# A change to a kernel

A Trainium2 kernel in raw Bass. Each change is traced through the code before it is run; then its result is given, and at the end why.

## The inputs

From the reference program:

~~~python
kernel_name = 'mk_hybrid_d1_jaxref_r8_c2da5f'
~~~

The reference program's inputs, by name, type and shape:

~~~text
L0_attn_a_x: float32 [16, 512, 128]
L0_attn_a_ln0_w: float32 [128]
L0_attn_a_ln0_b: float32 [128]
L0_attn_a_ln1_w: float32 [4, 128]
L0_attn_a_ln1_b: float32 [4, 128]
L0_attn_a_ln2_w: float32 [4, 128]
L0_attn_a_ln2_b: float32 [4, 128]
L0_attn_a_time_decay: float32 [4, 128]
L0_attn_a_time_first: float32 [4, 128]
L0_attn_a_tmk: float32 [4, 128]
L0_attn_a_tmv: float32 [4, 128]
L0_attn_a_tmr: float32 [4, 128]
L0_attn_a_Wk: float32 [4, 128, 128]
L0_attn_a_Wv: float32 [4, 128, 128]
L0_attn_a_Wr: float32 [4, 128, 128]
L0_attn_a_Wo: float32 [4, 128, 128]
L0_attn_a_cmk: float32 [4, 128]
L0_attn_a_cmr: float32 [4, 128]
L0_attn_a_Wck: float32 [4, 512, 128]
L0_attn_a_Wcv: float32 [4, 128, 512]
L0_attn_a_Wcr: float32 [4, 128, 128]
L0_attn_b_w_qkv: float32 [192, 128]
L0_attn_b_w_out: float32 [128, 64]
L0_attn_b_b_out: float32 [128]
L0_ffn_w_gate: float32 [352, 128]
L0_ffn_w_up: float32 [352, 128]
L0_ffn_w_down: float32 [128, 352]
~~~

## The kernel

This version passes the check below. Parts that the changes do not touch are left out, as marked.

~~~python
from contextlib import ExitStack
import concourse.bass as bass
from concourse import mybir
F32 = mybir.dt.float32
U32 = mybir.dt.uint32
I32 = mybir.dt.int32
ALU = mybir.AluOpType
ACT = mybir.ActivationFunctionType
AX = mybir.AxisListType.X
L, NB, T, C, F, I, D = 4, 16, 512, 128, 512, 352, 64
NT = T // 128
NR = L * NB
EPS = 1e-5
JUST_OVER_1 = 1.0 + 2.0 ** -22
SIXTH_UP, LEAST_UP = JUST_OVER_1 / 6.0, JUST_OVER_1 * 1e-12
# ... lines 16 to 23 stand in the diff
Q_G, Q_U, Q_D, NQ = 0, 384, 768, 1120
KC = [(0, 128), (128, 128), (256, 96)]
Q_AT = 58
FFN_AT = NR + 5
LN2_LAG = 6
# ... lines 29 to 31 left out
class Waits:
    def __init__(self, engine):
        self.engine, self.seen = engine, {}
    def wait_ge(self, semaphore, value):
        if value > self.seen.get(semaphore, 0):
            self.seen[semaphore] = value
            self.engine.wait_ge(semaphore, value)
class Steps:
    def __init__(self, semaphore):
        self.semaphore, self.n = semaphore, 0
    def next(self):
        self.n += 1
        return self.semaphore, 1
    def so_far(self):
        return self.semaphore, self.n
class Bank:
    def __init__(self, ap):
        self.ap, self.until = ap, (None, 0)
    def hand_over(self, semaphore, value):
        before, self.until = self.until, (semaphore, value)
        return before
def hybrid_program(nc, x_in, weights, vecs, rows, fp4w, qkv, wout, mask, ident, out):
    ctx = ExitStack()
    with ctx:
        def sb(name, shape, dt=F32):
            return ctx.enter_context(nc.sbuf_tensor(name, shape, dt))
        def ring(name, n, shape):
            return [sb(f"{name}{k}", shape) for k in range(n)]
        def sem(name):
            return ctx.enter_context(nc.semaphore("s_" + name))
        class Norm:
            def __init__(self, name, size, lag=0, beside=None):
                self.size, self.lag = size, lag
                self.stats, self.z = sem(name + "_stats"), sem(name + "_z")
                if beside:
                    self.nr, self.st2, self.rs2, at = beside.nr, beside.st2, beside.rs2, NT
                else:
                    self.nr, at = sem(name + "_nr"), 0
                    self.st2, self.rs2 = ring(name + "_st", size, [128, 2 * NT, 3]), ring(name + "_rs", size, [128, 3, 2 * NT])
                self.st, self.rs = [k[:, at:at + NT, :] for k in self.st2], [k[:, :, at:at + NT] for k in self.rs2]
# ... lines 72 to 78 left out
        capt, now = sb("capt", [128, L]), sb("now", [128, L])
# ... lines 80 to 89 left out
        mhalf = sb("mhalf", [128, 2 * NT])
        ps = ctx.enter_context(nc.psum_tensor("ps", [128, 8, 512], F32))
        bank = [Bank(ps[:, k, :]) for k in range(8)]
        bT, bK, bV, bO, bF0, bF1, bR, bKV = bank
        pT, pK, pV, pO, pF0, pF1, pR, pKV = [k.ap for k in bank]
        bT2, pT2 = bT, pT
        z1, z2 = ring("z1", 2, [128, T]), ring("z2", 2, [128, T])
# ... lines 97 to 106 stand in the diff
        big = sb("big", [128, 4, T])
# ... lines 108 to 114 stand in the diff
        lent_T, lent_O, lent_V, lent_X, lent_Y, lent_M = {}, {}, {}, {}, {}, {}
        az, ax, av = z2, xc, sr
        WE = big[:, 0:2, :].rearrange("p a (k c) -> p (a k) c", k=4)
        P, PT = [kf[1], big], [kf[2], kf[0]]
        bS, pS, bY, pY = [bF0, bF1, bR, bF0], [pF0, pF1, pR, pF0], [bT, bO, bT, bO], [pT, pO, pT, pO]
        xi = ring("xi", 2, [128, T])
        iz = xi
        xsc = ring("xsc", 2, [128, 2, 32])
        hsc, ham = ring("hsc", 2, [128, 2, 88]), ring("ham", 2, [128, 11, 9])
        wsc = sb("wsc", [128, 2, 70])
        sm = ring("sm", 2, [128, 3, NT])
        n_in, n_1 = Norm("in", 2), Norm("ln1", 3)
        n_2 = Norm("ln2", 3, LN2_LAG, n_1)
        n_f, n_a = Norm("ff", 2), Norm("at", 2)
        x_here = [sem(f"x_here{b}") for b in range(4)] + [sem(f"x_here{4 * b}_on") for b in range(1, 4)]
        w_here = [sem(f"w_here{l}") for l in range(L)]
# ... lines 131 to 146 stand in the diff
        sq_done = [sem("kfsq0"), sem("kfsq1")]
        cr_mm, cr_done, kv_mm, gate_done, x_done = [sem(k) for k in ("cr_mm", "cr", "kv_mm", "gate", "x")]
        q_steps, q_y, q_xq, q_turned, wg_done, wu_done, wd_done = [sem(k) for k in (
            "q_steps", "q_y", "q_xq", "q_turned", "wg", "wu", "wd")]
        aw_mm, aw_done = sem("aw_mm"), sem("aw")
        f_res, fx_am, fx_s, fx_ri, fx_y, fx_m, fx_t, fx_q, fx_xq, f_turned, fx_done = [sem(k) for k in (
            "f_res", "fx_am", "fx_s", "fx_ri", "fx_y", "fx_m", "fx_t", "fx_q", "fx_xq", "f_turned", "fx")]
        g_mm, u_mm, silu_done, hu_done, fh_am, fh_s, fh_ri = [sem(k) for k in (
            "g_mm", "u_mm", "silu", "hu", "fh_am", "fh_s", "fh_ri")]
        fh_y, fh_m, fh_t, fh_q, fh_xq = [[sem(f"{k}{half}") for half in range(2)] for k in ("fh_y", "fh_m", "fh_t", "fh_q", "fh_xq")]
        h_turned, hq_done = [[sem(f"{k}{n}") for n in range(3)] for k in ("h_turned", "hq")]
        fx_x, down_mm, f_x = sem("fx_x"), sem("down_mm"), sem("f_x")
        a_bias, a_turned, ax_done, ag_mm, av_mm, ag_done, av_done = [sem(k) for k in (
            "a_bias", "a_turned", "ax", "ag_mm", "av_mm", "ag", "av")]
        sim_mm, msk_done, amax_done, ap_done, ari_done, p_turned, pt_done, pv_mm, a_x = [sem(k) for k in (
# ... lines 162 to 164 left out
        to_toks = lambda k: row[:, k:k + 1, :].to_broadcast([128, NT, 128])
        blocks = lambda a: a.rearrange("p (k b) -> p k b", b=16)
        spread = lambda s, n: s.unsqueeze(2).to_broadcast([128, n, 16])
        w_of = lambda r, k: W[:, r // NB, k * 128:(k + 1) * 128]
        v_of = lambda r, k: vec[:, k, r // NB:r // NB + 1]
# ... lines 170 to 176 stand in the diff
            return t - FFN_AT if FFN_AT <= t < FFN_AT + NB else t - FFN2_AT + NB if FFN2_AT <= t < FFN2_AT + NB else None
        def att_job(t):
            return t - ATT_AT if ATT_AT <= t < ATT_AT + NB else None
        def vector():
            e = nc.vector
            w = Waits(e)
            def stats(g, n, src):
                w.wait_ge(g.nr, n + g.lag - g.size + 1)
                for k in range(NT // 2):
                    last = e.bn_stats(g.of(g.st, n)[:, 2 * k:2 * k + 2, :].rearrange("p a s -> p (a s)"),
                                      src[:, k * 256:(k + 1) * 256].rearrange("p (a c) -> p c a", a=2))
                last.then_inc(g.stats, 1)
            def prepare_vectors():
                w.wait_ge(small_here, 48)
                e.tensor_scalar(omt[:, :, :], vec[:, TMK:TMR + 1, :], -1.0, 1.0, ALU.mult, ALU.add).then_inc(vecs_done, 1)
                e.tensor_scalar(capt[:, :], vec[:, TF, :], -1.0, CAP, ALU.mult, ALU.add).then_inc(capt_done, 1)
                e.tensor_tensor(cw[:, :, :], vec[:, CMK:CMR + 1, :], vec[:, LN2W:LN2W + 1, :].to_broadcast([128, 2, L]), ALU.mult).then_inc(vecs_done, 1)
                e.tensor_tensor(cp[:, :, :], vec[:, CMK:CMR + 1, :], vec[:, LN2B:LN2B + 1, :].to_broadcast([128, 2, L]), ALU.mult).then_inc(vecs_done, 1)
                w.wait_ge(vecs_done, 3)
                e.tensor_tensor(cz[:, :, :], vec[:, LN2W:LN2W + 1, :].to_broadcast([128, 2, L]), cw[:, :, :], ALU.subtract).then_inc(vecs_done, 1)
                w.wait_ge(ew_done, 1)
                e.tensor_scalar(wneg[:, :], ew[:, :], -1.0, None, ALU.mult).then_inc(vecs_done, 1)
                w.wait_ge(capt_done, 1)
                e.tensor_tensor(capt[:, :], capt[:, :], ew[:, :], ALU.add).then_inc(vecs_done, 1)
                e.tensor_tensor(now[:, :], vec[:, TF, :], ew[:, :], ALU.subtract).then_inc(vecs_done, 1)
            def prepare(u):
                if u in (0, 4, 8, 12):
                    prepare_layer(u // 4)
# ... lines 205 to 211 stand in the diff
                    for k, (matrix, mix) in enumerate(((WK, TMK), (WV, TMV), (WR, TMR))):
                        e.tensor_scalar(WE[:, 2 * k, :], wk(matrix), vec[:, mix, 0:1], None, ALU.mult)
                        e.tensor_scalar(WE[:, 2 * k + 1, :], wk(matrix), omt[:, mix - TMK, 0:1], None, ALU.mult).then_inc(we_done, 1)
            def block_max(am, values):
                return e.tensor_reduce(am, values, AX, ALU.max, apply_absolute_value=True)
            def block_scale(s, am):
                return e.tensor_scalar(s, am, SIXTH_UP, LEAST_UP, ALU.mult, ALU.max)
# ... lines 219 to 227 left out
            def weights_rounded(u):
                if u == 0:
# ... lines 230 to 234 left out
                    e.tensor_scalar(qm, qm, 1.0, MAGIC, ALU.max, ALU.mult).then_inc(q_steps, 1)
                    w.wait_ge(q_steps, 5)
                    e.tensor_tensor(qt, qw, qm, ALU.add).then_inc(q_steps, 1)
                    w.wait_ge(q_steps, 6)
                    e.tensor_tensor(qt, qt, qm, ALU.subtract).then_inc(q_steps, 1)
            def init_stats(b):
                if 0 <= b < NB:
                    w.wait_ge(x_here[b if b < 4 else 3 + b // 4], 16 if b < 4 else 64)
                    stats(n_in, b, X[b])
            def init_affine(b):
                if 0 <= b < NB:
                    w.wait_ge(small_here, 48)
                    w.wait_ge(n_in.z, b + 1)
                    e.tensor_tensor(by_tok(iz[b % 2]), by_tok(iz[b % 2]), to_toks(0), ALU.mult).then_inc(in_x, 1)
                    w.wait_ge(in_x, 2 * b + 1)
                    e.tensor_tensor(by_tok(X[b]), by_tok(iz[b % 2]), to_toks(1), ALU.add).then_inc(in_x, 1)
            def bn1(r):
# ... lines 252 to 257 stand in the diff
                    w.wait_ge(dh1_done, r + 1 - EARLY)
                    e.scalar_tensor_tensor(out=xt[r % 2][:, :], in0=dh1[r % 2][:, :], scalar=v_of(r, TMK), in1=h1[r % 2][:, 0:T],
                                           op0=ALU.mult, op1=ALU.add).then_inc(xt_done, 1)
            def mix_rt(r):
                if EARLY <= r < NR:
                    w.wait_ge(r_mm, r - 2)
                    w.wait_ge(dh1_done, r + 1 - EARLY)
                    e.scalar_tensor_tensor(out=sr[r % 3][:, :], in0=dh1[r % 2][:, :], scalar=v_of(r, TMR), in1=h1[r % 2][:, 0:T],
                                           op0=ALU.mult, op1=ALU.add).then_inc(xr_done, 1)
            def mix_v(r):
                if EARLY <= r < NR:
                    w.wait_ge(v_mm, r - 1)
                    w.wait_ge(dh1_done, r + 1 - EARLY)
                    e.scalar_tensor_tensor(out=xv[r % 2][:, :], in0=dh1[r % 2][:, :], scalar=v_of(r, TMV), in1=h1[r % 2][:, 0:T],
                                           op0=ALU.mult, op1=ALU.add).then_inc(xv_done, 1)
            def scan_pp(r):
                if 0 <= r < NR:
                    w.wait_ge(vecs_done, VECS)
                    w.wait_ge(consts, PADS)
                    w.wait_ge(d_done, r - 1)
                    w.wait_ge(k_done, r + 1)
                    e.tensor_tensor_scan(pp[r % 2][:, 1:T + 1], col(wneg, r).to_broadcast([128, T]), pK[:, :], -1e38,
                                         ALU.add, ALU.max).then_inc(pp_done, 1)
            def sub_d(r):
                if 0 <= r < NR:
                    w.wait_ge(args_done, r - 1)
                    w.wait_ge(argr_done, r - 1)
# ... lines 285 to 331 stand in the diff
                    e.tensor_tensor(X[r % NB][:, :], X[r % NB][:, :], pO[:, :], ALU.add).then_inc(xa_done, 1)
            def bn2(r):
                if 0 <= r < NR:
                    w.wait_ge(xa_done, r + 1)
                    stats(n_2, r, X[r % NB])
            def mix_k(r):
                if 0 <= r < NR:
# ... lines 339 to 341 left out
                    e.scalar_tensor_tensor(out=xk[r % 2][:, :], in0=pT2[:, :], scalar=cw[:, 0, r // NB:r // NB + 1], in1=past[r % 2][:, 0, :],
                                           op0=ALU.mult, op1=ALU.add).then_inc(xm_done, 1)
            def mix_r(r):
                if 0 <= r < NR:
# ... lines 346 to 348 left out
                    e.scalar_tensor_tensor(out=xc[r % 2][:, :], in0=pT2[:, :], scalar=cw[:, 1, r // NB:r // NB + 1], in1=past[r % 2][:, 1, :],
                                           op0=ALU.mult, op1=ALU.add).then_inc(xm_done, 1)
            def gate(r):
                if 0 <= r < NR:
                    w.wait_ge(cr_done, r + 1)
                    w.wait_ge(kv_mm, r + 1)
                    e.scalar_tensor_tensor(out=cr[r % 2][:, :], in0=cr[r % 2][:, :], scalar=1.0, in1=pKV[:, :],
                                           op0=ALU.add, op1=ALU.mult).then_inc(gate_done, 1)
            def f_bn(n):
                if n in range(2 * NB):
                    w.wait_ge(f_res if n < NB else a_x, n % NB + 1)
                    stats(n_f, n, X[n % NB])
# ... lines 361 to 374 left out
            def fx_add(n):
                if n in range(2 * NB):
                    w.wait_ge(fx_m, n + 1)
                    e.scalar_tensor_tensor(out=fz[n % 3][:, 0:T], in0=pX[:, :], scalar=FLOOR, in1=fz[n % 3][:, 0:T],
                                           op0=ALU.max, op1=ALU.subtract).then_inc(fx_t, 1)
            def fx_sub(n):
                if n in range(2 * NB):
                    w.wait_ge(fx_t, n + 1)
                    e.scalar_tensor_tensor(out=fz[n % 3][:, 0:T], in0=pX[:, :], scalar=FLOOR, in1=fz[n % 3][:, 0:T],
                                           op0=ALU.max, op1=ALU.subtract).then_inc(fx_q, 1)
            def mul_up(n, j):
                if n in range(2 * NB):
# ... lines 387 to 391 left out
                    e.tensor_tensor(hh[n % 3][:, j * I:(j + 1) * I], th[i % 2][:, 0:I], pU[j % 2][:, 0:I],
                                    ALU.mult).then_inc(hu_done, 1)
# ... lines 394 to 408 left out
            def fh_add(n, k):
                if n in range(2 * NB):
                    w.wait_ge(fh_m[k], n + 1)
                    h = by_two(halves(hh[n % 3], k))
                    e.scalar_tensor_tensor(out=h, in0=pM, scalar=FLOOR, in1=h, op0=ALU.max, op1=ALU.subtract).then_inc(fh_t[k], 1)
            def fh_sub(n, k):
                if n in range(2 * NB):
                    w.wait_ge(fh_t[k], n + 1)
                    h = by_two(halves(hh[n % 3], k))
                    e.scalar_tensor_tensor(out=h, in0=pM, scalar=FLOOR, in1=h, op0=ALU.max, op1=ALU.subtract).then_inc(fh_q[k], 1)
            def a_bn(n):
                if n in range(NB):
                    w.wait_ge(f_x, n + 1)
                    stats(n_a, n, X[n])
            def a_mask(n, i):
                if n in range(NB):
# ... lines 425 to 427 left out
                    e.tensor_tensor(last, last, msk[:, :], ALU.add).then_inc(msk_done, 1)
# ... lines 429 to 438 left out
            def a_add(n):
                if n in range(NB):
# ... lines 441 to 443 left out
                    for j in range(NT):
                        last = e.scalar_tensor_tensor(
                            out=chunk(X[n], j), in0=chunk(pKV, j), scalar=sm[n % 2][:, 0, j:j + 1], in1=chunk(X[n], j),
                            op0=ALU.mult, op1=ALU.add)
                    last.then_inc(a_x, 1)
            prepare_vectors()
            for t in range(TICKS):
# ... lines 451 to 462 left out
                a_mask(att_job(t - 6), 3)
                a_max(att_job(t - 6), 3)
                a_inverse(att_job(t - 7))
                scan_pp(t - 5)
# ... lines 467 to 473 stand in the diff
                a_bn(att_job(t - 2))
                init_stats(t)
                a_add(att_job(t - 7))
# ... lines 477 to 482 stand in the diff
                mul_up(ffn_job(t - 5), 2)
                fx_scale(ffn_job(t - 2))
                mul_up(ffn_job(t - 5), 3)
                fh_sub(ffn_job(t - 6), 0)
# ... lines 487 to 490 left out
                mix_v(t - 5)
                fx_inverse(ffn_job(t - 2))
                prepare(t - 2)
                weights_rounded(t - Q_AT - 3)
# ... lines 495 to 501 stand in the diff
            e = nc.gpsimd
# ... lines 503 to 513 stand in the diff
                e.tensor_scalar(rs[:, 2, :], st[:, :, 2], scale / 128.0, eps, ALU.mult, ALU.add).then_inc(*own.next())
                e.tensor_scalar(rs[:, 1, :], st[:, :, 1], -1.0, None, ALU.mult)
                w.wait_ge(*own.so_far())
                e.tensor_tensor(rs[:, 0, :], rs[:, 2, :], mhalf[:, 0:k], ALU.pow).then_inc(*own.next())
                w.wait_ge(*own.so_far())
                e.tensor_tensor(rs[:, 1, :], rs[:, 1, :], rs[:, 0, :], ALU.mult).then_inc(done, 1)
            def rsqrt(g, n, scale=1.0, eps=EPS):
                w.wait_ge(g.z, n - g.size + 1)
                w.wait_ge(g.stats, n + 1)
                roots(g.of(g.rs, n), g.of(g.st, n), g.nr, scale, eps)
            def init_rsqrt(b):
                if 0 <= b < NB:
                    rsqrt(n_in, b, 1.0 + EPS, EPS * EPS)
            def weights_divided(u):
                if u == 0:
                    w.wait_ge(q_steps, 3)
                    e.tensor_tensor(blocks(qw), blocks(qw), spread(wsc[:, 0, :], NQ // 16), ALU.mult).then_inc(q_y, 1)
            def weights_scaled(u):
                if u == 0:
                    w.wait_ge(q_steps, 7)
                    e.tensor_tensor(blocks(qw), blocks(qt), spread(wsc[:, 1, :], NQ // 16), ALU.mult).then_inc(q_xq, 1)
# ... lines 535 to 547 stand in the diff
                for j in range(parts, NT):
                    last = e.tensor_scalar(chunk(dst, j), chunk(src, j), rs[:, 0, j:j + 1], rs[:, 1, j:j + 1], ALU.mult, ALU.add)
                last.then_inc(done, 1)
            def norm1_rest(r):
                if 0 <= r < NR:
                    w.wait_ge(turned1, r - 1)
                    normalise(n_1, r, X[r % NB], z1[r % 2], 3, z1_rest)
            def norm2_rest(r):
                if 0 <= r < NR:
                    w.wait_ge(turned2, r - 1)
                    normalise(n_2, r, X[r % NB], z2[r % 2], 2, z2_rest)
            def sub_dh1(r):
                if EARLY <= r < NR:
# ... lines 561 to 563 left out
                    w.wait_ge(h1_done, r + 1)
                    e.tensor_tensor(dh1[r % 2][:, :], h1[r % 2][:, 1:T + 1], h1[r % 2][:, 0:T], ALU.subtract).then_inc(dh1_done, 1)
            def arg_r(r):
                if 0 <= r < NR:
                    w.wait_ge(vecs_done, VECS)
# ... lines 569 to 580 stand in the diff
                    e.tensor_tensor(er[r % 2][:, :], er[r % 2][:, :], rc[r % 2][:, :], ALU.mult).then_inc(y_done, 1)
            def scaled_p(r):
                if 0 <= r < NR:
                    w.wait_ge(p_done, r + 1)
                    w.wait_ge(seed_done, r + 1)
                    e.tensor_tensor(p[r % 2][:, :], p[r % 2][:, :], rc[r % 2][:, :], ALU.mult).then_inc(ps_done, 1)
            def first_past(r):
                if 0 <= r < NR and r % NB < 2:
                    w.wait_ge(vecs_done, VECS)
                    w.wait_ge(xm_done, 2 * r - 2)
                    e.tensor_scalar(past[r % 2][:, :, 0:1], cp[:, :, r // NB:r // NB + 1], 1.0, 0.0, ALU.mult, ALU.add).then_inc(pads, 1)
            def add_xb(r):
                if 0 <= r < NR:
                    w.wait_ge(gate_done, r + 1)
                    e.tensor_tensor(X[r % NB][:, :], X[r % NB][:, :], cr[r % 2][:, :], ALU.add).then_inc(x_done, 1)
            def add_res(n):
                if n in range(NB):
                    w.wait_ge(x_done, NR - NB + n + 1)
                    w.wait_ge(xi_here[n % 2], 16 * (n // 2 + 1))
                    e.tensor_tensor(X[n][:, :], X[n][:, :], xi[n % 2][:, :], ALU.add).then_inc(f_res, 1)
# ... lines 601 to 603 left out
            def fx_divided(n):
                if n in range(2 * NB):
                    w.wait_ge(fx_ri, n + 1)
                    e.tensor_tensor(blocks(fz[n % 3][:, 0:T]), blocks(fz[n % 3][:, 0:T]), spread(xsc[n % 2][:, 0, :], 32),
                                    ALU.mult).then_inc(fx_y, 1)
            def fx_scaled(n):
                if n in range(2 * NB):
                    w.wait_ge(fx_q, n + 1)
                    e.tensor_tensor(blocks(fz[n % 3][:, 0:T]), blocks(fz[n % 3][:, 0:T]), spread(xsc[n % 2][:, 1, :], 32),
                                    ALU.mult).then_inc(fx_xq, 1)
            def fh_divided(n, k):
                if n in range(2 * NB):
                    w.wait_ge(fh_ri, n + 1)
                    h = blocks(halves(hh[n % 3], k))
                    e.tensor_tensor(h, h, spread(hsc[n % 2][:, 0, k * 44:(k + 1) * 44], 44), ALU.mult).then_inc(fh_y[k], 1)
            def fh_scaled(n, k):
                if n in range(2 * NB):
                    w.wait_ge(fh_q[k], n + 1)
                    h = blocks(halves(hh[n % 3], k))
                    e.tensor_tensor(h, h, spread(hsc[n % 2][:, 1, k * 44:(k + 1) * 44], 44), ALU.mult).then_inc(fh_xq[k], 1)
# ... lines 624 to 626 left out
            def add_bias(n):
                if n in range(NB):
                    w.wait_ge(n_a.z, n + 1)
                    e.tensor_tensor(by_tok(X[n]), by_tok(X[n]), to_toks(2), ALU.add).then_inc(a_bias, 1)
            constants()
            for t in range(TICKS):
                sub_dh1(t - 6)
                add_res(ffn_job(t + 4))
                mul_y(t - 9)
                weights_divided(t - Q_AT - 2)
                a_rsqrt(att_job(t - 5))
# ... lines 638 to 648 stand in the diff
                rsqrts(t - 4)
                norm1_rest(t - 4)
                norm2_rest(t - 10)
                init_rsqrt(t - 2)
                fh_divided(ffn_job(t - 8), 1)
                f_rsqrt(ffn_job(t - 2))
                weights_scaled(t - Q_AT - 5)
        def scalar():
            e = nc.scalar
            w = Waits(e)
            def normalise(g, n, src, dst, parts=NT):
                rs = g.of(g.rs, n)
                w.wait_ge(g.nr, n + g.lag + 1)
                for j in range(parts):
                    last = e.activation(chunk(dst, j), chunk(src, j), ACT.Identity, bias=rs[:, 1, j:j + 1],
                                        scale=rs[:, 0, j:j + 1])
                last.then_inc(g.z, 1)
            def prepare_vectors():
                w.wait_ge(small_here, 48)
                e.activation(ew[:, :], vec[:, TD, :], ACT.Exp).then_inc(ew_done, 1)
            def weights_kept():
                for n, (dst, scale, done) in enumerate(((WG, 1.0, wg_done), (WU, 1.0, wu_done))):
                    w.wait_ge(q_turned, n + 1)
                    e.activation(dst[:, :], pT[:, 0:I], ACT.Copy, scale=scale).then_inc(done, 1)
                w.wait_ge(q_turned, 3)
                for n, (o, k) in enumerate(KC):
                    last = e.activation(WD[0:k, n, :], pT[0:k, o:o + 128], ACT.Copy)
                last.then_inc(wd_done, 1)
            def folded_kept():
                w.wait_ge(aw_mm, 1)
                e.activation(AW[:, :, :], pT[:, 0:256].rearrange("p (a b) -> p a b", a=2), ACT.Copy).then_inc(aw_done, 1)
            def init_z(b):
                if 0 <= b < NB:
                    w.wait_ge(in_x, 2 * b - 2)
# ... lines 683 to 687 left out
            def norm1(r):
                if 0 <= r < NR:
                    w.wait_ge(turned1, r - 1)
                    normalise(n_1, r, X[r % NB], z1[r % 2], 3)
            def keep_h1(r):
                if 0 <= r < NR:
                    w.wait_ge(consts, PADS)
                    for early_use in (k_done, v_mm, r_mm):
# ... lines 696 to 701 left out
                    e.activation(h1[r % 2][:, 1:T + 1], pT[:, :], ACT.Identity, bias=v_of(r, LN1B),
                                 scale=v_of(r, LN1W)).then_inc(h1_done, 1)
            def tanh_r(r):
                if 0 <= r < NR:
                    w.wait_ge(*lent_V[r])
                    w.wait_ge(r_mm, r + 1)
                    e.activation(pV[:, :], pR[:, :], ACT.Tanh, scale=0.5).then_inc(sr_done, 1)
# ... lines 709 to 728 stand in the diff
                    w.wait_ge(argr_done, r + 1)
                    e.activation(er[r % 2][:, :], er[r % 2][:, :], ACT.Exp, bias=col(now, r)).then_inc(er_done, 1)
# ... lines 731 to 744 stand in the diff
                    normalise(n_2, r, X[r % NB], z2[r % 2], 2)
            def keep_past(r):
                if 0 <= r < NR:
                    w.wait_ge(vecs_done, VECS)
                    w.wait_ge(xm_done, 2 * r - 2)
                    w.wait_ge(turned2, r + 1)
                    for k in range(2):
                        last = e.activation(past[r % 2][:, k, 1:T], pT2[:, 0:T - 1], ACT.Identity, bias=v_of(r, LN2B),
                                            scale=cz[:, k, r // NB:r // NB + 1])
                    last.then_inc(past_done, 1)
            def relu(r, f):
                if 0 <= r < NR:
                    w.wait_ge(kv_mm, r - 2)
                    w.wait_ge(kf_mm[f], r + 1)
                    e.activation(kf[r % 3][:, f, :], (pF0, pF1)[f % 2][:, :], ACT.Relu).then_inc(relu_done[f], 1)
            def square(r, k):
                if 0 <= r < NR:
# ... lines 762 to 764 left out
                    e.activation(both, both, ACT.Square).then_inc(sq_done[k], 1)
            def tanh_c(r):
                if 0 <= r < NR:
                    w.wait_ge(x_done, r - 1)
                    w.wait_ge(cr_mm, r + 1)
                    e.activation(cr[r % 2][:, :], pR[:, :], ACT.Tanh, scale=0.5).then_inc(cr_done, 1)
# ... lines 771 to 779 left out
            def keep_fx(n):
                if n in range(2 * NB):
                    w.wait_ge(argr_done, NR)
                    w.wait_ge(args_done, NR)
                    w.wait_ge(u_mm, NT * n - NT)
                    w.wait_ge(f_turned, n + 1)
                    e.activation(fx[n % 2][:, :], pT[:, :], ACT.Copy).then_inc(fx_done, 1)
            def silu(n, j):
                if n in range(2 * NB):
                    i = NT * n + j
                    w.wait_ge(rwkv_done, NR)
# ... lines 791 to 793 left out
            def fx_magic(n):
                if n in range(2 * NB):
                    w.wait_ge(*lent_X[n])
                    w.wait_ge(fx_y, n + 1)
                    e.activation(pX[:, :], fz[n % 3][:, 0:T], ACT.Abs, scale=STEP).then_inc(fx_m, 1)
            def fh_magic(n, k):
                if n in range(2 * NB):
# ... lines 801 to 803 left out
                    e.activation(pM, by_two(halves(hh[n % 3], k)), ACT.Abs, scale=STEP).then_inc(fh_m[k], 1)
            def keep_hq(n, i):
                if n in range(2 * NB):
                    o, k = KC[i]
                    w.wait_ge(kv_mm, NR)
                    w.wait_ge(aa_done, NR)
                    w.wait_ge(bb_done, NR)
                    w.wait_ge(down_mm, n - 1)
                    w.wait_ge(h_turned[i], n + 1)
                    e.activation(hq[n % 2][i][0:k, :], (pT, pO, pV)[i][0:k, :], ACT.Copy).then_inc(hq_done[i], 1)
# ... lines 814 to 906 left out
        def tensor():
# ... lines 908 to 913 left out
            def weights_turned():
                w.wait_ge(q_xq, 1)
                for n, (off, done) in enumerate(((Q_G, wg_done), (Q_U, wu_done))):
                    w.wait_ge(*bT.hand_over(done, 1))
                    for o, k in KC:
                        last = e.transpose(pT[:, o:o + k], qw[0:k, off + o:off + o + 128], idn[0:k, 0:k])
                    last.then_inc(q_turned, 1)
                w.wait_ge(*bT.hand_over(wd_done, 1))
                for o, k in KC:
                    last = e.transpose(pT[0:k, o:o + 128], qw[:, Q_D + o:Q_D + o + k], idn[:, :])
                last.then_inc(q_turned, 1)
            def folded():
                w.wait_ge(att_here, 48)
                w.wait_ge(*bT.hand_over(aw_done, 1))
                e.matmul(pT[:, 0:128], wqkv[:, 0, :], wqkv[:, 1, :], start=True, stop=True)
                e.matmul(pT[:, 128:256], wqkv[:, 2, :], wo_s[:, :], start=True, stop=True).then_inc(aw_mm, 1)
# ... lines 930 to 933 left out
            def turn1(r):
                if 0 <= r < NR:
                    w.wait_ge(small_here, 48)
                    w.wait_ge(*bT.hand_over(h1_done, r + 1))
                    w.wait_ge(n_1.z, r + 1)
                    w.wait_ge(z1_rest, r + 1)
                    turn(pT, z1[r % 2], turned1)
            def keys(r):
                if 0 <= r < NR:
                    w.wait_ge(*bK.hand_over(d_done, r + 1))
                    w.wait_ge(w_here[r // NB], 16)
                    if r < EARLY:
                        w.wait_ge(we_done, 1)
                        w.wait_ge(h1_done, r + 1)
                        e.matmul(pK[:, :], WE[:, 0, :], h1[r % 2][:, 1:T + 1], start=True, stop=False)
                        e.matmul(pK[:, :], WE[:, 1, :], h1[r % 2][:, 0:T], start=False, stop=True).then_inc(k_done, 1)
                    else:
                        w.wait_ge(xt_done, r + 1 - EARLY)
# ... lines 952 to 958 stand in the diff
                        w.wait_ge(h1_done, r + 1)
                        e.matmul(pV[:, :], WE[:, 2, :], h1[r % 2][:, 1:T + 1], start=True, stop=False)
                        e.matmul(pV[:, :], WE[:, 3, :], h1[r % 2][:, 0:T], start=False, stop=True).then_inc(v_mm, 1)
                    else:
                        w.wait_ge(xv_done, r + 1 - EARLY)
                        e.matmul(pV[:, :], w_of(r, WV), xv[r % 2][:, :], start=True, stop=True).then_inc(v_mm, 1)
            def receptance(r):
                if 0 <= r < NR:
                    w.wait_ge(*bR.hand_over(sr_done, r + 1))
                    if r < EARLY:
                        w.wait_ge(we_done, 3)
                        w.wait_ge(h1_done, r + 1)
                        e.matmul(pR[:, :], WE[:, 4, :], h1[r % 2][:, 1:T + 1], start=True, stop=False)
                        e.matmul(pR[:, :], WE[:, 5, :], h1[r % 2][:, 0:T], start=False, stop=True).then_inc(r_mm, 1)
# ... lines 973 to 975 left out
            def lend_T(r):
                if 0 <= r < NR:
                    lent_T[r] = bT.hand_over(aa_done, r + 1)
            def lend_V(r):
                if 0 <= r < NR:
                    lent_V[r] = bV.hand_over(p_done, r + 1)
            def lend_O(r):
                if 0 <= r < NR:
                    lent_O[r] = bO.hand_over(rwkv_done, r + 1)
            def output(r):
                if 0 <= r < NR:
                    w.wait_ge(*bO.hand_over(xa_done, r + 1))
                    w.wait_ge(rwkv_done, r + 1)
                    w.wait_ge(w_mixed, W_OPS * (r // NB + 1))
                    for j in range(NT):
                        last = e.matmul(chunk(pO, j), chunk(rc[r % 2], j), w_of(r, WO), start=True, stop=True)
                    last.then_inc(wo_mm, 1)
            def turn2(r):
                if 0 <= r < NR:
                    w.wait_ge(*bT2.hand_over(xm_done, 2 * r + 2))
                    w.wait_ge(n_2.z, r + 1)
                    w.wait_ge(z2_rest, r + 1)
                    turn(pT2, z2[r % 2], turned2)
            def ff_keys(r, f):
                if 0 <= r < NR:
                    w.wait_ge(xm_done, 2 * r + 1)
                    w.wait_ge(*(bF0, bF1)[f % 2].hand_over(relu_done[f], r + 1))
                    e.matmul((pF0, pF1)[f % 2][:, :], w_of(r, WCK + f), xk[r % 2][:, :], start=True, stop=True).then_inc(kf_mm[f], 1)
            def ff_gate(r):
                if 0 <= r < NR:
                    w.wait_ge(*bR.hand_over(cr_done, r + 1))
# ... lines 1007 to 1010 left out
            def ff_values(r, half):
                if 0 <= r < NR:
                    if half == 0:
                        w.wait_ge(*bKV.hand_over(gate_done, r + 1))
                    w.wait_ge(sq_done[half], r + 1)
                    w.wait_ge(w_mixed, W_OPS * (r // NB + 1))
# ... lines 1017 to 1022 left out
            def f_turn(n):
                if n in range(2 * NB):
                    w.wait_ge(*bT.hand_over(fx_done, n + 1))
                    w.wait_ge(fx_xq, n + 1)
                    turn(pT, fz[n % 3], f_turned)
# ... lines 1028 to 1036 left out
            def f_gate(n, j):
                if n in range(2 * NB):
                    w.wait_ge(wg_done, 1)
                    w.wait_ge(*bG[j % 2].hand_over(silu_done, NT * n + j + 1))
                    w.wait_ge(fx_done, n + 1)
                    e.matmul(pG[j % 2][:, 0:I], chunk(fx[n % 2], j), WG[:, :], start=True, stop=True).then_inc(g_mm, 1)
            def f_up(n, j):
                if n in range(2 * NB):
                    w.wait_ge(wu_done, 1)
                    w.wait_ge(*bU[j % 2].hand_over(hu_done, NT * n + j + 1))
# ... lines 1047 to 1217 left out
~~~

## The check

Each version is built for the chip and then run in the instruction-level simulator with its race detector on. The run must end, and the outputs must be finite and agree with the reference within bounds. A version can fail by a data race, a semaphore race, a deadlock, NaN or inf, wrong values, a read of memory that it has not written, or a refusal by the build. The simulator fills memory that was never written with NaN and refuses most reads of bytes that still belong to an earlier tile.

## Change 1, to the kernel above

~~~diff
--- before.py
+++ after.py
@@ -16,8 +16,8 @@
 MAGIC = 1.5 * 2.0 ** 22
 STEP, FLOOR = 2.0 ** 22, 1.25 * 2.0 ** 22
 LN2 = 0.6931471805599453
-SEED = LN2 * (127.0 - 0.04367744889921346)
-CUBIC, LEAD = 0.9991106956842978, 1.000889996847986
+SEED = LN2 * 0.5 * (127.0 - 0.048852061236122075)
+VERTEX, REST, LEAD = 1.4972871244454433, 0.7471212163971999, 1.0056154043227372
 CAP, BIG = 30.0, 3.0e38
 WK, WV, WR, WO, WCK, WCR, WCV, NW = 0, 1, 2, 3, 4, 8, 9, 13
 LN1W, LN1B, LN2W, LN2B, TD, TF, TMK, TMV, TMR, CMK, CMR, NV = range(12)
@@ -97,10 +97,9 @@
         h1 = ring("h1", 2, [128, T + 1])
         sr, p = ring("sr", 3, [128, T]), ring("p", 2, [128, T])
         xv = ring("xv", 2, [128, T])
-        pp, ab = ring("pp", 2, [128, T + 1]), ring("ab", 2, [128, 2, T + 1])
-        dd, ed, now_sum = ring("d", 2, [128, T]), ring("ed", 2, [128, T]), ring("now", 2, [128, 4, T])
-        ek, er, rv = [[k[:, n, :] for k in now_sum] for n in (0, 2, 3)]
-        rc, ag = [ring(k, 2, [128, T]) for k in ("rc", "ag")]
+        pp, aa, bb = [ring(k, 2, [128, T + 1]) for k in ("pp", "aa", "bb")]
+        dd, ed, er = ring("d", 2, [128, T]), ring("ed", 2, [128, 2, T]), ring("er", 2, [128, T])
+        s1, rv, rc, ag = [ring(k, 2, [128, T]) for k in ("s1", "rv", "rc", "ag")]
         dh1, past = ring("dh1", 2, [128, T]), ring("past", 2, [128, 2, T])
         xt, xk, xc, cr = [ring(k, 2, [128, T]) for k in ("xt", "xk", "xc", "cr")]
         kf = ring("kf", 3, [128, 4, T])
@@ -108,7 +107,7 @@
         Wl = [W[:, l, :] for l in range(L)]
         hh = [Wl[k][:, 0:NT * I] for k in range(3)]
         qw, qm, qt = Wl[0][:, 0:NQ], Wl[1][:, 0:NQ], Wl[2][:, 0:NQ]
-        hq = [[Wl[3][:, k * T:(k + 1) * T] for k in range(3)], [ed[0], ed[1], ek[0]]]
+        hq = [[Wl[3][:, k * T:(k + 1) * T] for k in range(3)], [ed[0][:, 0, :], ed[0][:, 1, :], ed[1][:, 0, :]]]
         fz, fx, th = z1 + [h1[0][:, 0:T]], dd, er
         bX, pX, bG, pG, bU, pU = bK, pK, [bV, bF0], [pV, pF0], [bO, bF1], [pO, pF1]
         pM = ps[:, 6:8, 0:I]
@@ -131,16 +130,16 @@
         small_here, att_here, fp4_here, stored = sem("small_here"), sem("att_here"), sem("fp4_here"), sem("stored")
         xi_here = [sem("xi_here0"), sem("xi_here1")]
         consts, ew_done, vecs_done, w_mixed, we_done = [sem(k) for k in ("consts", "ew", "vecs", "w_mixed", "we")]
-        in_x, capt_done = sem("in_x"), sem("capt")
+        in_x, capt_done, ready = sem("in_x"), sem("capt"), sem("ready")
         z2_rest = sem("z2_rest")
         z1_rest = sem("z1_rest")
         turned1, h1_done, dh1_done, xt_done, xr_done, xv_done, k_done, v_mm, r_mm, sr_done = [sem(k) for k in (
             "turned1", "h1", "dh1", "xt", "xr", "xv", "k", "v_mm", "r_mm", "sr")]
         pp_done, d_done, args_done, argr_done, ed_done, ek_done, er_done = [sem(k) for k in (
             "pp", "d", "args", "argr", "ed", "ek", "er")]
-        vs_done, bb_done, aa_done, nd_done, seed_done, y_done, ps_done, sq1_done = [sem(k) for k in (
-            "vs", "bb", "aa", "nd", "seed", "y", "ps", "sq1")]
-        u_done, p_done, rwkv_done = [sem(k) for k in ("u", "gated", "rwkv")]
+        rv_done, s1_done, bb_done, aa_done, den_done, seed_done, y_done, ps_done, sq1_done = [sem(k) for k in (
+            "rv", "s1", "bb", "aa", "den", "seed", "y", "ps", "sq1")]
+        num_done, p_done, rwkv_done, den2_done = [sem(k) for k in ("num", "gated", "rwkv", "den2")]
         wo_mm, xa_done, turned2, past_done, pads, xm_done = [sem(k) for k in (
             "wo_mm", "xa", "turned2", "past", "pads", "xm")]
         kf_mm, relu_done = [[sem(f"{k}{f}") for f in range(4)] for k in ("kf_mm", "relu")]
@@ -170,7 +169,7 @@
         col = lambda a, r: a[:, r // NB:r // NB + 1]
         halves = lambda a, k: a[:, k * 2 * I:(k + 1) * 2 * I]
         by_two = lambda a: a.rearrange("p (a b) -> p a b", a=2)
-        PADS = 1 + 6
+        PADS = 1 + 8
         W_OPS = 2
         VECS = 7
         def ffn_job(t):
@@ -205,7 +204,7 @@
             def prepare_layer(l):
                 wk = lambda k, n=1: W[:, l, k * 128:(k + n) * 128]
                 w.wait_ge(w_here[l], 16)
-                e.tensor_scalar(wk(WO), wk(WO), -0.5 * LEAD, None, ALU.mult).then_inc(w_mixed, 1)
+                e.tensor_scalar(wk(WO), wk(WO), 0.5 * LEAD, None, ALU.mult).then_inc(w_mixed, 1)
                 e.tensor_scalar(wk(WCV, 4), wk(WCV, 4), 0.5, None, ALU.mult).then_inc(w_mixed, 1)
                 if l == 0:
                     w.wait_ge(vecs_done, 1)
@@ -252,6 +251,18 @@
                 if 0 <= r < NR:
                     w.wait_ge(in_x if r < NB else x_done, 2 * r + 2 if r < NB else r - NB + 1)
                     stats(n_1, r, X[r % NB])
+            def variances(s):
+                if 0 <= s < NR + LN2_LAG:
+                    lo, hi = 0 if s < NR else NT, 2 * NT if s >= LN2_LAG else NT
+                    rs, st = n_1.rs2[s % 3][:, :, lo:hi], n_1.st2[s % 3][:, lo:hi, :]
+                    w.wait_ge(n_1.z, min(s - 2, NR))
+                    w.wait_ge(z1_rest, min(s - 2, NR))
+                    w.wait_ge(n_2.z, s - LN2_LAG - 2)
+                    w.wait_ge(z2_rest, s - LN2_LAG - 2)
+                    w.wait_ge(n_1.stats, min(s + 1, NR))
+                    w.wait_ge(n_2.stats, s - LN2_LAG + 1)
+                    e.tensor_scalar(rs[:, 1, :], st[:, :, 1], -1.0, None, ALU.mult)
+                    e.tensor_scalar(rs[:, 2, :], st[:, :, 2], 1.0 / 128.0, EPS, ALU.mult, ALU.add).then_inc(ready, 1)
             def mix_t(r):
                 if EARLY <= r < NR:
                     w.wait_ge(k_done, r - 1)
@@ -285,47 +296,45 @@
                     w.wait_ge(pp_done, r + 1)
                     e.scalar_tensor_tensor(out=dd[r % 2][:, :], in0=pK[:, :], scalar=col(ew, r), in1=pp[r % 2][:, 0:T],
                                            op0=ALU.add, op1=ALU.subtract).then_inc(d_done, 1)
-            def mul_vs(r):
+            def mul_rv(r):
                 if 0 <= r < NR:
                     w.wait_ge(er_done, r + 1)
+                    w.wait_ge(v_mm, r + 1)
+                    w.wait_ge(p_done, r - 1)
+                    e.tensor_tensor(rv[r % 2][:, :], er[r % 2][:, :], pV[:, :], ALU.mult).then_inc(rv_done, 1)
+            def mul_s1(r):
+                if 0 <= r < NR:
                     w.wait_ge(ek_done, r + 1)
                     w.wait_ge(v_mm, r + 1)
-                    w.wait_ge(p_done, r - 1)
                     w.wait_ge(aa_done, r - 1)
-                    e.tensor_tensor(now_sum[r % 2][:, 1::2, :], now_sum[r % 2][:, 0::2, :],
-                                    pV.unsqueeze(1).to_broadcast([128, 2, T]), ALU.mult).then_inc(vs_done, 1)
+                    e.tensor_tensor(s1[r % 2][:, :], ed[r % 2][:, 1, :], pV[:, :], ALU.mult).then_inc(s1_done, 1)
             def scan_bb(r):
                 if 0 <= r < NR:
-                    w.wait_ge(consts, PADS)
-                    w.wait_ge(nd_done, r - 1)
+                    w.wait_ge(den_done, r - 1)
+                    w.wait_ge(ek_done, r + 1)
                     w.wait_ge(ed_done, r + 1)
-                    w.wait_ge(ek_done, r + 1)
-                    e.tensor_tensor_scan(ab[r % 2][:, 0, 1:T + 1], pT[:, :], ek[r % 2], 0.0, ALU.mult, ALU.add).then_inc(bb_done, 1)
+                    e.tensor_tensor_scan(bb[r % 2][:, 1:T + 1], pT[:, :], ed[r % 2][:, 1, :], 0.0,
+                                         ALU.mult, ALU.add).then_inc(bb_done, 1)
             def scan_aa(r):
                 if 0 <= r < NR:
-                    w.wait_ge(consts, PADS)
-                    w.wait_ge(nd_done, r - 1)
+                    w.wait_ge(num_done, r - 1)
                     w.wait_ge(ed_done, r + 1)
-                    w.wait_ge(vs_done, r + 1)
-                    e.tensor_tensor_scan(ab[r % 2][:, 1, 1:T + 1], pT[:, :], now_sum[r % 2][:, 1, :], 0.0, ALU.mult, ALU.add).then_inc(aa_done, 1)
-            def mul_u(r):
-                if 0 <= r < NR:
-                    w.wait_ge(sq1_done, r + 1)
-                    w.wait_ge(ps_done, r + 1)
-                    e.scalar_tensor_tensor(out=pO[:, :], in0=pO[:, :], scalar=CUBIC, in1=p[r % 2][:, :],
-                                           op0=ALU.add, op1=ALU.mult).then_inc(u_done, 1)
+                    w.wait_ge(s1_done, r + 1)
+                    e.tensor_tensor_scan(aa[r % 2][:, 1:T + 1], pT[:, :], s1[r % 2][:, :], 0.0,
+                                         ALU.mult, ALU.add).then_inc(aa_done, 1)
             def gated(r):
                 if 0 <= r < NR:
-                    w.wait_ge(u_done, r - 1)
+                    w.wait_ge(rwkv_done, r - 1)
                     w.wait_ge(sr_done, r + 1)
-                    w.wait_ge(nd_done, r + 1)
+                    w.wait_ge(num_done, r + 1)
                     e.scalar_tensor_tensor(out=p[r % 2][:, :], in0=pV[:, :], scalar=1.0, in1=rv[r % 2][:, :],
                                            op0=ALU.add, op1=ALU.mult).then_inc(p_done, 1)
             def rwkv(r):
                 if 0 <= r < NR:
-                    w.wait_ge(u_done, r + 1)
-                    e.scalar_tensor_tensor(out=rc[r % 2][:, :], in0=er[r % 2][:, :], scalar=2.0, in1=pO[:, :],
-                                           op0=ALU.subtract, op1=ALU.mult).then_inc(rwkv_done, 1)
+                    w.wait_ge(sq1_done, r + 1)
+                    w.wait_ge(ps_done, r + 1)
+                    e.scalar_tensor_tensor(out=rc[r % 2][:, :], in0=pO[:, :], scalar=REST, in1=p[r % 2][:, :],
+                                           op0=ALU.add, op1=ALU.mult).then_inc(rwkv_done, 1)
             def add_xa(r):
                 if 0 <= r < NR:
                     w.wait_ge(wo_mm, r + 1)
@@ -467,7 +476,6 @@
                 mul_up(ffn_job(t - 5), 0)
                 gated(t - 6)
                 sub_d(t - 5)
-                mul_u(t - 7)
                 bn2(t - 8)
                 rwkv(t - 7)
                 fx_max(ffn_job(t - 2))
@@ -477,6 +485,7 @@
                 fx_add(ffn_job(t - 3))
                 mul_up(ffn_job(t - 5), 1)
                 fx_sub(ffn_job(t - 3))
+                variances(t - 3)
                 mix_t(t - 4)
                 fh_add(ffn_job(t - 6), 0)
                 init_affine(t - 1)
@@ -495,7 +504,8 @@
                 fh_scale(ffn_job(t - 5))
                 mix_r(t - 9)
                 fh_add(ffn_job(t - 6), 1)
-                mul_vs(t - 5)
+                mul_rv(t - 5)
+                mul_s1(t - 5)
                 fh_inverse(ffn_job(t - 5))
                 a_mask(att_job(t - 5), 0)
         def gpsimd():
@@ -503,11 +513,9 @@
             w, own = Waits(e), Steps(sem("gpsimd_steps"))
             def constants():
                 e.memset(mhalf[:, :], -0.5).then_inc(consts, 1)
-                for bufs, value in ((h1, 0.0), (pp, -1e38)):
+                for bufs, value in ((h1, 0.0), (pp, -1e38), (aa, 0.0), (bb, 0.0)):
                     for k in bufs:
                         e.memset(k[:, 0:1], value).then_inc(consts, 1)
-                for k in ab:
-                    e.memset(k[:, :, 0:1], 0.0).then_inc(consts, 1)
             def roots(rs, st, done, scale=1.0, eps=EPS):
                 k = st.shape[1]
                 w.wait_ge(consts, PADS)
@@ -535,13 +543,12 @@
             def rsqrts(s):
                 if 0 <= s < NR + LN2_LAG:
                     lo, hi = 0 if s < NR else NT, 2 * NT if s >= LN2_LAG else NT
-                    w.wait_ge(n_1.z, min(s - 2, NR))
-                    w.wait_ge(z1_rest, min(s - 2, NR))
-                    w.wait_ge(n_2.z, s - LN2_LAG - 2)
-                    w.wait_ge(z2_rest, s - LN2_LAG - 2)
-                    w.wait_ge(n_1.stats, min(s + 1, NR))
-                    w.wait_ge(n_2.stats, s - LN2_LAG + 1)
-                    roots(n_1.rs2[s % 3][:, :, lo:hi], n_1.st2[s % 3][:, lo:hi, :], n_1.nr)
+                    rs = n_1.rs2[s % 3][:, :, lo:hi]
+                    w.wait_ge(consts, PADS)
+                    w.wait_ge(ready, s + 1)
+                    e.tensor_tensor(rs[:, 0, :], rs[:, 2, :], mhalf[:, 0:hi - lo], ALU.pow).then_inc(*own.next())
+                    w.wait_ge(*own.so_far())
+                    e.tensor_tensor(rs[:, 1, :], rs[:, 1, :], rs[:, 0, :], ALU.mult).then_inc(n_1.nr, 1)
             def normalise(g, n, src, dst, parts, done):
                 rs = g.of(g.rs, n)
                 w.wait_ge(g.nr, n + g.lag + 1)
@@ -569,12 +576,16 @@
                     w.wait_ge(rwkv_done, r - 1)
                     w.wait_ge(d_done, r + 1)
                     e.tensor_scalar(er[r % 2][:, :], dd[r % 2][:, :], col(capt, r), -BIG, ALU.min, ALU.max).then_inc(argr_done, 1)
-            def add_nd(r):
-                if 0 <= r < NR:
-                    w.wait_ge(vs_done, r + 1)
+            def add_den(r):
+                if 0 <= r < NR:
+                    w.wait_ge(rv_done, r + 1)
                     w.wait_ge(bb_done, r + 1)
+                    e.tensor_tensor(er[r % 2][:, :], er[r % 2][:, :], bb[r % 2][:, 0:T], ALU.add).then_inc(den_done, 1)
+            def add_num(r):
+                if 0 <= r < NR:
+                    w.wait_ge(rv_done, r + 1)
                     w.wait_ge(aa_done, r + 1)
-                    e.tensor_tensor(now_sum[r % 2][:, 2:4, :], now_sum[r % 2][:, 2:4, :], ab[r % 2][:, :, 0:T], ALU.add).then_inc(nd_done, 1)
+                    e.tensor_tensor(rv[r % 2][:, :], rv[r % 2][:, :], aa[r % 2][:, 0:T], ALU.add).then_inc(num_done, 1)
             def mul_y(r):
                 if 0 <= r < NR:
                     w.wait_ge(seed_done, r + 1)
@@ -638,11 +649,12 @@
                 fh_scaled(ffn_job(t - 9), 0)
                 scaled_p(t - 9)
                 add_bias(att_job(t - 8))
+                add_num(t - 8)
                 fx_scaled(ffn_job(t - 6))
                 fx_divided(ffn_job(t - 5))
                 fh_divided(ffn_job(t - 8), 0)
                 fh_scaled(ffn_job(t - 9), 1)
-                add_nd(t - 8)
+                add_den(t - 8)
                 add_xb(t - 14)
                 first_past(t - 11)
                 arg_r(t - 7)
@@ -709,20 +721,20 @@
             def args(r):
                 if 0 <= r < NR:
                     w.wait_ge(vecs_done, VECS)
-                    w.wait_ge(vs_done, r - 1)
+                    w.wait_ge(s1_done, r - 1)
                     w.wait_ge(bb_done, r - 1)
                     w.wait_ge(d_done, r + 1)
-                    e.activation(ed[r % 2][:, :], dd[r % 2][:, :], ACT.Relu)
-                    e.activation(ek[r % 2][:, :], dd[r % 2][:, :], ACT.Relu, scale=-1.0).then_inc(args_done, 1)
+                    e.activation(ed[r % 2][:, 0, :], dd[r % 2][:, :], ACT.Relu)
+                    e.activation(ed[r % 2][:, 1, :], dd[r % 2][:, :], ACT.Relu, scale=-1.0).then_inc(args_done, 1)
             def exp_d(r):
                 if 0 <= r < NR:
                     w.wait_ge(*lent_T[r])
                     w.wait_ge(args_done, r + 1)
-                    e.activation(pT[:, :], ed[r % 2][:, :], ACT.Exp, scale=-1.0).then_inc(ed_done, 1)
+                    e.activation(pT[:, :], ed[r % 2][:, 0, :], ACT.Exp, scale=-1.0).then_inc(ed_done, 1)
             def exp_k(r):
                 if 0 <= r < NR:
                     w.wait_ge(args_done, r + 1)
-                    e.activation(ek[r % 2][:, :], ek[r % 2][:, :], ACT.Exp, scale=-1.0).then_inc(ek_done, 1)
+                    e.activation(ed[r % 2][:, 1, :], ed[r % 2][:, 1, :], ACT.Exp, scale=-1.0).then_inc(ek_done, 1)
             def exp_r(r):
                 if 0 <= r < NR:
                     w.wait_ge(vecs_done, VECS)
@@ -731,14 +743,16 @@
             def seeds(r):
                 if 0 <= r < NR:
                     w.wait_ge(wo_mm, r - 1)
-                    w.wait_ge(nd_done, r + 1)
-                    e.activation(rc[r % 2][:, :], er[r % 2][:, :].bitcast(I32), ACT.Exp, bias=SEED,
-                                 scale=-LN2 / 2.0 ** 23).then_inc(seed_done, 1)
+                    w.wait_ge(den_done, r + 1)
+                    e.activation(rc[r % 2][:, :], er[r % 2][:, :], ACT.Square).then_inc(den2_done, 1)
+                    w.wait_ge(den2_done, r + 1)
+                    e.activation(rc[r % 2][:, :], rc[r % 2][:, :].bitcast(I32), ACT.Exp, bias=SEED,
+                                 scale=-LN2 / 2.0 ** 24).then_inc(seed_done, 1)
             def square_1(r):
                 if 0 <= r < NR:
                     w.wait_ge(*lent_O[r])
                     w.wait_ge(y_done, r + 1)
-                    e.activation(pO[:, :], er[r % 2][:, :], ACT.Square, bias=-1.0).then_inc(sq1_done, 1)
+                    e.activation(pO[:, :], er[r % 2][:, :], ACT.Square, bias=-VERTEX).then_inc(sq1_done, 1)
             def norm2(r):
                 if 0 <= r < NR:
                     w.wait_ge(turned2, r - 1)
@@ -952,7 +966,7 @@
                         e.matmul(pK[:, :], w_of(r, WK), xt[r % 2][:, :], start=True, stop=True).then_inc(k_done, 1)
             def values(r):
                 if 0 <= r < NR:
-                    w.wait_ge(*bV.hand_over(vs_done, r + 1))
+                    w.wait_ge(*bV.hand_over(s1_done, r + 1))
                     w.wait_ge(w_here[r // NB], 16)
                     if r < EARLY:
                         w.wait_ge(we_done, 2)
~~~

### Trace

1. Hunks in order.
   - Constants: SEED is halved, CUBIC becomes VERTEX and REST, and LEAD changes.
   - Tiles: `ab` becomes `aa` and `bb`; `ek` becomes `ed[.][:, 1, :]`; `er`, `rv` and `s1` become separate rings.
   - `hq` takes its second set from slices of `ed`.
   - Semaphores: `ready`, `rv_done`, `s1_done`, `den_done`, `num_done` and `den2_done` are added; `vs`, `nd` and `u` go.
   - PADS goes from 7 to 9, and the sign of the WO scaling flips.
   - Vector gains `variances`, `mul_rv` and `mul_s1`, loses `mul_u` and `mul_vs`, and has its scans and `rwkv` edited.
   - GpSimd: the memsets change, `rsqrts` is cut to pow and multiply, and `add_nd` splits into `add_den` and `add_num`.
   - Scalar: `args`, `exp_d`, `exp_k`, `seeds` and `square_1` are edited.
   - Tensor: `values` hands bV over at `s1_done`.

2. Arithmetic. Squaring doubles log2, and scale `-LN2 / 2.0 ** 24` halves it again, so the seed is about 1/den. With y = den·seed near 1, (1 − 1.49729)² + 0.74712 = 0.9944, and times LEAD 1.005615 this is 1.0000. The slope of y·((y−V)²+REST) at 1 is 3 − 5.98915 + 2.24187 + 0.74712, about 0. The seed is off by at most about 1.7 percent, so the cubic remainder is near 5e-6. The old factor (y − 2) was negative and the new one is positive, which matches the flipped WO sign. Can the square overflow? `capt` caps er near e^30, whose square is near 1e26, within fp32. The values hold.

3. PADS. mhalf gives 1, and h1, pp, aa and bb give 2 each: 9 = 1 + 8. `scan_bb` and `scan_aa` drop their own PADS wait, but they write columns 1 to T only, and column 0 is read on GpSimd after `rsqrts` has waited for PADS. That closes.

4. pV. `tanh_r` overwrites pV after `s1_done`, while `mul_rv` also reads pV. `mul_rv(t - 5)` stands directly before `mul_s1(t - 5)` on Vector, and the Trainium skill calls that engine's queue strict FIFO. `stats` relies on the same in-order completion when only its `last` increments. No fault is established here.

5. ed, s1 and rv reuse. `args(r)` waits for `s1_done` and `bb_done` at r−1, which covers both readers of the ek half, and `bb_done` implies `ed_done`. `mul_s1` waits for `aa_done` r−1. `mul_rv` waits for `p_done` r−1, and `gated` has waited for `num_done`. `keep_hq` waits for `aa_done` and `bb_done` at NR before it reuses the ed slices. All are covered.

6. er and rc reuse. `add_den` overwrites er after `rv_done`, so `mul_rv` has read it. `arg_r(r)` waits for `rwkv_done` r−1, which follows `sq1_done`, the last read of er. `seeds` waits for `den2_done` between its two passes over rc. `rwkv` writes rc after `sq1_done` (hence `y_done`) and `ps_done`. Closed.

7. Operands. `square_1` takes bias −VERTEX as a plain number, as SEED already was; the Trainium skill allows immediate bias on ACTIVATE. Each Vector operation has at most one PSUM tensor input: `rwkv` reads only pO, and `scan_bb` only pT.

8. Moved work: `variances`. GpSimd formerly computed rs rows 1 and 2 itself, after waiting for stats. Now `rsqrts(s)` has `w.wait_ge(ready, s + 1)`, and only `variances(s)` on Vector increments `ready`, once per s. The reuse waits (n_1.z, z1_rest, n_2.z, z2_rest, both stats) moved to `variances` intact. The data side is complete.

9. Does the position of `variances` in Vector's program let every `ready` arrive in time? In Vector's loop the printed order within a tick is `gated(t - 6)`, `sub_d(t - 5)`, `bn2`, `rwkv(t - 7)`, ..., `variances(t - 3)`, `mix_t(t - 4)`. In GpSimd's loop it is `mul_y(t - 9)`, ..., `add_num(t - 8)`, ..., `add_den(t - 8)`, ..., `arg_r(t - 7)`, ..., `rsqrts(t - 4)`. Both loops run `for t in range(TICKS)`.

10. First trips by hand.
    - Vector ticks 3, 4 and 5 issue `variances(0)`, `(1)` and `(2)`, so `ready` is 3.
    - Vector tick 6 reaches `gated(0)`, which has `w.wait_ge(num_done, r + 1)`, so it needs num_done ≥ 1. `variances(3)` comes later in the same tick.
    - `num_done` reaches 1 only in `add_num(0)`, at GpSimd tick 8.
    - Before that, at the end of GpSimd tick 7, `rsqrts(3)` waits for `ready` ≥ 4.
    - The fourth increment comes from `variances(3)`, which is behind `gated(0)` on Vector.

11. Can anything break this ring? The guards hold: 0 ≤ 0 < NR for `gated` and `add_num`, and 0 ≤ 3 < NR + LN2_LAG for `rsqrts`. Nothing else increments `ready` or `num_done`. A waiting queue does not let later instructions pass. So Vector waits on `num_done`, GpSimd waits on `ready`, and each increment stands behind the other wait.

12. Why the earlier form had no such ring: the old `rsqrts(3)` needed `n_1.stats` ≥ 4 from `bn1(3)`, not a step placed after `gated(0)`. The tick that issues `bn1` is in left-out lines, but the ring above does not use it. A middle trip repeats the pattern: `rwkv(r)` at Vector tick r+7 needs `mul_y(r)` at GpSimd tick r+9, behind `rsqrts(r+4)` of tick r+8, whose `variances(r+4)` also stands in Vector tick r+7, after `rwkv(r)`.

13. Weighing. The arithmetic, buffer reuse and pads close. The ring at `gated(0)`, `add_num(0)`, `rsqrts(3)`, `variances(3)` exists on every schedule and is met near the start, before any output is stored. The forecast is a deadlock, with Vector held on `num_done` and GpSimd on `ready`.

Verdict before the run: it deadlocks (chance of passing: 4 in 100).

### Result

The version deadlocked.

~~~text
DeadlockException: Deadlock detected!
simulate(): machine quiescent with 14 timeline(s) still parked — deadlock:
  Core 0: DVE waits for PL, PL waits for DVE.
  Core 0: DVE is stuck at I-6392 (TensorScalarPtr, kernel.py:330): s_num (Sem167) is 0 and must be >= 1. PL I-11959 (TensorTensor, kernel.py:588) would add 1, but comes 10 instructions after I-11943, where PL is stuck; 63 more instructions would add to it.
  Core 0: PL is stuck at I-11943 (TensorTensor, kernel.py:549): s_ready (Sem138) is 3 and must be >= 4. DVE I-6402 (TensorScalarPtr, kernel.py:26
~~~

## Trying a fix

Step 10 found it: I-6392 is `gated(0)` with `s_num` at 0 of 1, I-11943 is `rsqrts(3)` with `s_ready` at 3 of 4, and I-11959 is `add_num(0)`. The cut last line shows I-6402. `variances(t - 3)` must stand before its tick's dependent waits.

~~~diff
--- before.py
+++ after.py
@@ -458,4 +458,5 @@
             prepare_vectors()
             for t in range(TICKS):
+                variances(t - 3)
                 fh_sub(ffn_job(t - 7), 1)
                 scan_bb(t - 6)
@@ -486,5 +487,4 @@
                 mul_up(ffn_job(t - 5), 1)
                 fx_sub(ffn_job(t - 3))
-                variances(t - 3)
                 mix_t(t - 4)
                 fh_add(ffn_job(t - 6), 0)
~~~

At the head of the tick, `variances(r+3)` and `variances(r+4)` precede `gated(r)` and `rwkv(r)`, so the ring opens. `bn2(s-6)` belongs to Vector tick s+2, and the reuse waits are met by earlier ticks. The new risk is the left-out call of `bn1`: at `t - 3` it would stand after the new wait. The lag of 6 against `bn2(t - 8)` makes `t - 2` likely. A pass is expected. Chance of passing: 82 in 100.

The patched version passed the check.

The pass confirms that `variances(t - 3)` at the head of the tick breaks the ring in the simulator; the patched version was not run on a chip. The patch cures the fault. It gives up only letting the earlier part of the tick, up to `fx_sub(ffn_job(t - 3))`, go ahead of `variances(t - 3)`. Directly before `gated(t - 6)` would open the printed ring too, untested. The forecast's `t - 2` for `bn1` is a guess at left-out lines.

## Why change 1 failed

The deciding rule, that a blocked instruction holds those behind it, is in the Trainium skill (strict FIFO on Vector and GpSimd queues), which also lists unsatisfiable semaphore waits as a cause of hangs. In the starting kernel `rsqrts` waited for the statistics directly and no `ready` existed. A chip would hang too; that is not run.

The trace in hindsight. The forecast was right. Steps 9 to 11 decided it, and they hold. Step 12's middle trip recounts correctly: with `variances(t - 3)` after `rwkv(t - 7)`, `variances(r + 4)` is in tick r + 7, behind `rwkv(r)`. Its remark that the old wait needed no step placed after `gated(0)`, and step 13's "before any output is stored", rest on left-out lines, though the ring needs neither. The closed questions on values, `pV`, `ed` and `rc` were not settled by the failing run, which stopped at `gated(0)`; the patched version, which differs only in where `variances(t - 3)` stands, passed the check, which supports them for the simulator.

To carry over. When part of a step moves from one in-order queue to another behind a new semaphore, check by tick that the new producer is issued before any wait on its queue that the consumer's queue satisfies only after consuming it.
